# A change to a kernel

A Trainium2 kernel in Tile. Each change is traced through the code before it is run; then its result is given, and at the end why.

## The kernel

This version passes the check below. Parts that the changes do not touch are left out, as marked.

~~~python
from contextlib import ExitStack
import concourse.bass as bass
import concourse.tile as tile
from concourse import mybir
from concourse._compat import with_exitstack
F32 = mybir.dt.float32
AF = mybir.ActivationFunctionType
ALU = mybir.AluOpType
AX = mybir.AxisListType
PSUM = bass.MemoryType.PSUM
P = 128
KT = 2
TB = 512
NCH = TB // P
TA = 256
NCA = TA // P
EPS = 1e-5
C_ID, C_CAUS, C_MEAN, C_NH, C_HM, C_HM2, C_WIN, C_END = 0, 128, 256, 384, 512, 520, 536, 792
V_C = 0
V_A = 4
VA = {"bq": 0, "bk": 2, "bo": 4, "g1": 6, "b1": 8, "g2": 10, "b2": 12, "bf1": 14, "bf2": 22}
VA_N = 24
V_F = V_A + 3 * VA_N
# ... lines 24 to 30 stand in the diff
    x_in = t["x"]
    B, S, D = x_in.shape
    NB = S // TB
    LA = t["Wq"].shape[0]
    DFF = t["W1"].shape[2]
    NF = DFF // P
    LF = t["wqkv"].shape[0]
    INNER = t["wo"].shape[1]
    HID = t["w2"].shape[1]
    NH = 8
    const = ctx.enter_context(tc.tile_pool(name="const", bufs=1))
    xdram = ctx.enter_context(tc.tile_pool(name="xdram", bufs=1, space=bass.MemoryType.DRAM))
    cst = const.tile([P, C_END], F32, name="cst")
    nc.sync.dma_start(cst, t["consts"])
    vec = const.tile([P, V_END], F32, name="vec")
    nc.sync.dma_start(vec, t["vecs"])
    ident = cst[:, C_ID : C_ID + P]
    caus = cst[:, C_CAUS : C_CAUS + P]
    mean_w = cst[:, C_MEAN : C_MEAN + P]
# ... lines 50 to 52 left out
    win = cst[:, C_WIN : C_WIN + 256]
    eps_t = const.tile([P, 1], F32, name="eps_t")
    nc.gpsimd.memset(eps_t, EPS)
    mhalf = const.tile([P, 16], F32, name="mhalf")
    nc.gpsimd.memset(mhalf, -0.5)
    mod = const.tile([P, 6, KT, B], F32, name="mod")
    omt = const.tile([P, LA, 8, 2, 8], F32, name="omt")
    bvb = const.tile([P, LA, D], F32, name="bvb")
    nc.gpsimd.dma_start(bvb, t["bv"].partition_broadcast(P))
    R_G0, R_B0, R_GE, R_BE = 0, B, 2 * B, 3 * B
    R_G1 = 4 * B
    R_B1, R_G2, R_B2 = R_G1 + LA, R_G1 + 2 * LA, R_G1 + 3 * LA - 1
    NROW = R_G1 + 4 * LA - 2
    nc.scalar.preload_act_table_set("natural_log_exp_and_others")
    def by_readiness(chains):
        live, now = [[at, i, g] for i, (g, at) in enumerate(chains)], 0.0
        while live:
            e = min(live)
            step = next(e[2], None)
            if step is None:
                live.remove(e)
# ... lines 74 to 123 stand in the diff
            for b in range(B)
            for n in range(NB)
        }
    xmid = parked("x", [P, NCH, D])
    hmid = parked("h", [P, KT, TB])
    with ExitStack() as c1:
        wp = c1.enter_context(tc.tile_pool(name="wA", bufs=1))
        psum = c1.enter_context(tc.tile_pool(name="psA", bufs=1, space=PSUM))
        brow = wp.tile([P, NROW, D], F32, name="brow")
        def mm_tile(name):
            return psum.tile([P, TB], F32, tag="mm", name=name, bufs=2)
        with tc.tile_pool(name="pro", bufs=1) as pro:
            wmod = pro.tile([P, KT, 6 * D], F32, name="wmod")
            nc.scalar.dma_start(wmod, t["wmod"].rearrange("(k p) n -> p k n", p=P))
            om_rep = pro.tile([P, LA, 8], F32, name="om_rep")
            for h in range(8):
                nc.gpsimd.dma_start(om_rep[16 * h : 16 * h + 16], t["omega"].rearrange("l d m -> d l m"))
            W = {}
            for l in range(LA):
                for n, (name, kts, width) in enumerate(
                    (("Wq", KT, D), ("Wk", KT, D), ("Wv", KT, D), ("Wo", KT, D), ("W1", KT, DFF), ("W2", NF, D))
                ):
                    w = wp.tile([P, kts, width], F32, name=f"{name}{l}")
# ... lines 147 to 150 left out
            cv = vec[:, V_C : V_C + KT * B]
            sg = pro.tile([P, KT * B], F32, name="sg")
            nc.scalar.activation(sg, cv, AF.Exp, scale=-1.0)
            nc.vector.tensor_scalar(sg, sg, 1.0, None, ALU.add)
            nc.vector.reciprocal(sg, sg)
            nc.vector.tensor_tensor(sg, sg, cv, ALU.mult)
            pm = mm_tile("pm")
            for m in range(6 * KT):
                for kt in range(KT):
                    nc.tensor.matmul(
                        pm[:, m * B : (m + 1) * B],
                        wmod[:, kt, m * P : (m + 1) * P],
                        sg[:, kt * B : (kt + 1) * B],
# ... lines 164 to 166 left out
            nc.vector.tensor_copy(mod.rearrange("p a k b -> p (a k b)"), pm[:, : 6 * KT * B])
            for i in (1, 4):
                nc.vector.tensor_scalar(mod[:, i], mod[:, i], 1.0, None, ALU.add)
            for i in (2, 5):
                sgn = pro.tile([P, KT, B], F32, name=f"sgn{i}")
                nc.vector.tensor_scalar(sgn, mod[:, i], 0.0, 2.0, ALU.is_ge, ALU.mult)
                nc.vector.tensor_scalar(sgn, sgn, -1.0, None, ALU.add)
                neg = pro.tile([P, KT, B], F32, name=f"neg{i}")
                nc.vector.tensor_scalar(neg, mod[:, i], -1.0, None, ALU.mult)
                nc.vector.tensor_tensor(neg, neg, mod[:, i], ALU.max)
                nc.vector.tensor_scalar(neg, neg, 0.25, None, ALU.max)
                nc.vector.tensor_tensor(mod[:, i], sgn, neg, ALU.mult)
            cols = pro.tile([P, NROW, KT], F32, name="cols")
            def col(i, *parts):
                op = parts[2] if len(parts) > 2 else ALU.add
                if len(parts) == 1:
                    nc.vector.tensor_copy(cols[:, i, :], parts[0])
                else:
                    nc.vector.tensor_tensor(cols[:, i, :], parts[0], parts[1], op)
            def va(l, name):
                o = V_A + l * VA_N + VA[name]
                return vec[:, o : o + KT]
# ... lines 189 to 191 left out
            for l in range(LA - 1):
                col(R_G2 + l, va(l, "g2"))
                col(R_B2 + l, va(l, "b2"), va(l + 1, "bo"))
# ... lines 195 to 199 left out
            for i in range(0, NROW, 2):
# ... lines 201 to 207 left out
                tp = mm_tile("rowtp").rearrange("p (a c) -> p a c", c=P)
# ... lines 209 to 219 left out
        work = c1.enter_context(tc.tile_pool(name="workA", bufs=2))
        rp = c1.enter_context(tc.tile_pool(name="rA", bufs=2))
        fp = c1.enter_context(tc.tile_pool(name="featA", bufs=2))
        sp = c1.enter_context(tc.tile_pool(name="smallA", bufs=2))
        def normed(src):
# ... lines 225 to 229 left out
            rs = sp.tile([P, NCA], F32, tag="rs", name="rs")
# ... lines 231 to 238 left out
        def turned(dn, dst, gain, bias):
            tp = mm_tile("ntp").rearrange("p (k c) -> p k c", k=KT)
            for kt in range(KT):
                for c in range(NCA):
                    nc.tensor.transpose(
                        tp[:, kt, c * P : (c + 1) * P], dn[:, c, kt * P : (kt + 1) * P], ident
                    )
            for kt in range(KT):
                nc.scalar.activation(dst[:, kt, :], tp[:, kt, :], AF.Identity, bias=bias(kt), scale=gain(kt))
        def scaled(dn, gi, bi, plus=None):
            r = work.tile([P, NCA, D], F32, tag="res", name="res", bufs=5)
            add = brow[:, bi, :].unsqueeze(1).to_broadcast([P, NCA, D])
            if plus is not None:
                nc.gpsimd.tensor_tensor(plus, plus, add, ALU.add)
                add = plus
# ... lines 254 to 260 left out
        par = rp.tile([P, 2], F32, tag="par", name="par", bufs=1)
        nc.vector.tensor_reduce(par, hmask.rearrange("p (i q) -> p q i", q=2), AX.X, ALU.add)
        vpads = [
            rp.tile([P, NCA, 8, 4, 16], F32, tag=f"vp{i}", name=f"vp{i}", bufs=1) for i in range(2)
# ... lines 265 to 267 left out
        turn = [0]
        def favor_layer(b, n, l, h, hres):
            va = V_A + l * VA_N
            def v(name, i=0):
                return vec[:, va + VA[name] + i : va + VA[name] + i + 1]
            om = omt[:, l].rearrange("p h s m -> p (h s m)")
            xs, xq = {}, {}
            for wn, bn in (("Wq", "bq"), ("Wk", "bk")):
                pq = mm_tile("pq").rearrange("p (g c) -> p g c", g=KT)
# ... lines 277 to 344 left out
            def scores(c):
                cs = slice(c * P, (c + 1) * P)
                scs = [psum.tile([P, KT, 2, P], F32, tag="sc", name="sc", bufs=4) for _ in range(4)]
                for g in range(KT):
                    for i in range(4):
                        rs_ = slice(32 * i, 32 * i + 32)
# ... lines 351 to 376 left out
            sm = sp.tile([P, NCA, KT, P], F32, tag="sum", name="sum", bufs=1)
# ... lines 378 to 386 left out
            else:
                half = sp.tile([P, KT, P], F32, tag="stm", name="sth")
# ... lines 389 to 405 left out
            rr = sp.tile([P, NCA * KT, P], F32, tag="rr", name="rr", bufs=1)
# ... lines 407 to 412 left out
            for c in range(NCA):
                cs = slice(c * P, (c + 1) * P)
                st = states[c]
                for g in range(KT):
                    if st is not None:
                        nc.tensor.matmul(
                            nd[:, g, cs], st[:, g, :], qf[:, g, cs], start=True, stop=False,
                            skip_group_check=True,
                        )
                    for q in range(2):
                        for i in range(4):
                            nc.tensor.matmul(
# ... lines 425 to 429 left out
                                skip_group_check=True,
# ... lines 431 to 435 left out
            rt = mm_tile("rt").rearrange("p (g c) -> p g c", g=KT)
# ... lines 437 to 439 left out
            rb = fp.tile([P, KT, TA], F32, tag="rb", name="rb", bufs=1)
# ... lines 441 to 445 left out
            po = mm_tile("po").rearrange("p (c d) -> p c d", c=NCA)
            for c in range(NCA):
# ... lines 448 to 455 left out
                nc.vector.tensor_tensor(s[:, c, :], po[:, c, :], hres[:, c, :], ALU.add)
            dn = normed(s)
            yield 1.8, 4.5
            h1 = hp.tile([P, KT, TA], F32, tag="h1", name="h1", bufs=2)
            turned(dn, h1, lambda k: v("g1", k), lambda k: v("b1", k))
            hres = scaled(dn, R_G1 + l, R_B1 + l)
            yield 0.5, 1.3
            acc = psum.tile([P, NCA, D], F32, tag="acc", name="acc", bufs=1)
            fr = {}
            for f in range(NF + 1):
                if f < NF:
                    pf = psum.tile([P, TA], F32, tag="sc", name="pf", bufs=4)
# ... lines 468 to 476 left out
                    nc.scalar.activation(fr[f], pf, AF.Relu, bias=v("bf1", f))
                if f > 0:
                    for c in range(NCA):
                        nc.tensor.matmul(
                            acc[:, c, :],
# ... lines 482 to 485 left out
                            skip_group_check=True,
                        )
                if f == 0:
                    yield 0.9, 0.6
                elif f < NF:
                    yield 1.8, 0.0
            s = work.tile([P, NCA, D], F32, tag="s", name="s2")
            for c in range(NCA):
                nc.vector.tensor_tensor(s[:, c, :], acc[:, c, :], hres[:, c, :], ALU.add)
            dn = normed(s)
            yield 0.9, 4.5
# ... lines 497 to 499 left out
            turned(dn, h2, lambda k: v("g2", k), lambda k: v("b2", k))
            hres = scaled(dn, R_G2 + l, R_B2 + l)
            yield 0.5, 1.3
            return h2, hres
        def favor_stack(b):
            for n in range(S // TA):
                xin = work.tile([P, NCA, D], F32, tag="xin", name="xin")
# ... lines 507 to 510 left out
                yield 0.0, 5.0
                h = hp.tile([P, KT, TA], F32, tag="h", name="h0")
                turned(dn, h, lambda k: mod[:, 1, k, b : b + 1], lambda k: mod[:, 0, k, b : b + 1])
                hres = scaled(dn, R_G0 + b, R_B0 + b)
                yield 0.5, 1.3
                for l in range(LA):
                    h, hres = yield from favor_layer(b, n, l, h, hres)
                x1 = scaled(h, R_GE + b, R_BE + b, xin)
                at = n * NCA % NCH
                blk = b, n * TA // TB
                nc.sync.dma_start(xmid[blk][:, at : at + NCA, :], x1)
                dn = normed(x1)
                yield 0.0, 9.0
                hm = hp.tile([P, KT, TA], F32, tag="hm", name="hm", bufs=1)
                turned(dn, hm, lambda k: mod[:, 4, k, b : b + 1], lambda k: mod[:, 3, k, b : b + 1])
                nc.sync.dma_start(hmid[blk][:, :, at * P : at * P + TA], hm)
# ... lines 527 to 537 stand in the diff
            return psum.tile([P, TB], F32, tag="mm", name=name, bufs=2)
        def new_stream(b, n, before):
            s = strm.tile([P, 2 * TB + 1], F32, tag="s", name=f"s_{b}_{n}")
            if before is None:
                nc.gpsimd.memset(s[:, TB : TB + 1], 0.0)
            else:
                nc.gpsimd.tensor_copy(s[:, TB : TB + 1], before[:, 2 * TB : 2 * TB + 1])
# ... lines 545 to 843 stand in the diff
    "Wk": "L0_attn_Wk",
    "Wv": "L0_attn_Wv",
    "Wo": "L0_attn_Wo",
    "W1": "L0_attn_W1",
    "W2": "L0_attn_W2",
    "bv": "L0_attn_bv",
    "omega": "L0_attn_omega",
    "wmod": "L0_wmod",
    "wqkv": "L0_ffn_wqkv",
    "wo": "L0_ffn_wo",
    "w1": "L0_ffn_w1",
    "w2": "L0_ffn_w2",
    "q_scale": "L0_ffn_q_scale",
    "k_scale": "L0_ffn_k_scale",
}
def _consts():
# ... lines 860 to 872 left out
def _rope(S, dh=64, window=128):
    import numpy as np
    f = np.float32
    half = np.arange(0, dh, 2, dtype=f)
    inv = f(1.0) / np.power(f(10000.0), half / f(dh))
    pos = np.arange(S, dtype=f)
    fr = pos[:, None] * inv[None, :]
    fr = np.concatenate([fr, fr], -1)
    base = (half + f(0.4 * dh)) / f(1.4 * dh)
    power = (pos - f(S // 2)) / f(window // 2)
    scale = np.power(base[None, :], power[:, None])
    scale = np.concatenate([scale, scale], -1)
    sgn = np.where(np.arange(dh) < dh // 2, f(-1.0), f(1.0))
    out = []
    for v in (np.cos(fr), np.sin(fr) * sgn):
        qk = np.stack([v * scale * f(8.0), v / scale], 1).astype(f)
        out.append(np.ascontiguousarray(qk.reshape(S // P, P, 2, dh).transpose(1, 0, 2, 3)))
    return out
def _vecs(inp):
# ... lines 892 to 898 left out
    for kt in range(KT):
        for b in range(c.shape[0]):
            v[:, V_C + kt * c.shape[0] + b] = c[b, kt * P : (kt + 1) * P]
    names = {
        "bq": "bq", "bk": "bk", "bo": "bo", "g1": "ln1_g", "b1": "ln1_b",
        "g2": "ln2_g", "b2": "ln2_b", "bf1": "bf1", "bf2": "bf2",
    }
    for l in range(3):
        for n, src in names.items():
            put(V_A + l * VA_N + VA[n], inp["L0_attn_" + src][l])
    for l in range(2):
        o = V_F + l * VF_N
        put(o + VF["lg"], inp["L0_ffn_ln_g"][l])
        put(o + VF["lb"], inp["L0_ffn_ln_b"][l])
# ... lines 913 to 918 left out
def kernel(**inputs):
# ... lines 920 to 932 left out
    shape = inp["L0_attn_x"].shape
# ... lines 934 to 938 left out
~~~

## The check

Each version is built for the chip and then run in the instruction-level simulator with its race detector on. The run must end, and the outputs must be finite and agree with the reference within bounds. A version can fail by a data race, a semaphore race, a deadlock, NaN or inf, wrong values, a read of memory that it has not written, or a refusal by the build. The simulator fills memory that was never written with NaN and refuses most reads of bytes that still belong to an earlier tile. Tile gives a tile its slot at its first write; tiles of one tag take their slots in the order in which the code first writes them, while other ready work may be reordered; a deadlock over slots is found when the kernel is built. The race detector takes semaphore waits and drains, with what follows from them, as order. Queue order serves between TensorE's matmuls and transposes, except in the row-tile case below; on another engine it does not order a compute instruction's write after an earlier compute instruction's read, whatever the distance. It also counts as data races, when nothing orders them, two engines on one PSUM bank and 32-partition quadrant, reads included; two matmuls from different row tiles of one tiling mode into one bank and quadrant; and two Pool instructions in which different Q7 cores both read or both write the same 16 partitions, the cores being counted from each operand's start partition. A wait on an engine's compute instruction covers its earlier compute instructions. Most reads of SBUF or PSUM bytes last written under another tensor's name are refused, padding included.

## Change 1, to the kernel above

~~~diff
--- before.py
+++ after.py
@@ -24,7 +24,7 @@
 VF = {"lg": 0, "lb": 2, "b1a": 4, "b1g": 10, "b2": 16}
 VF_N = 18
 V_END = V_F + 2 * VF_N
-HID_CH = [114] * 5 + [112]
+HID_CH = [128] * 5 + [42]
 @with_exitstack
 def block_kernel(ctx: ExitStack, tc: tile.TileContext, t: dict, out: bass.AP):
     nc = tc.nc
@@ -74,50 +74,18 @@
                 continue
             now = max(now, e[0]) + step[0]
             e[0] = now + step[1]
-    def pipelined(chains, lag):
-        chains, live = iter(chains), []
-        while True:
-            if not live or (len(live) == 1 and live[0][1] >= lag):
-                g = next(chains, None)
-                if g is not None:
-                    live.append([g, 0])
-                elif not live:
-                    return
+    def woven(chains):
+        chains, live, newest = iter(chains), [], None
+        coming = next(chains, None)
+        while coming or live:
+            if coming and (newest is None or newest not in live or newest[1] >= coming[1]):
+                newest = [coming[0], 0]
+                live.append(newest)
+                coming = next(chains, None)
             for e in list(live):
                 e[1] += 1
                 if next(e[0], live) is live:
                     live.remove(e)
-    def staggered(chains, lag):
-        chains, live, turn = iter(chains), [], 0
-        while True:
-            if turn % lag == 0:
-                g = next(chains, None)
-                if g is not None:
-                    live.append(g)
-            if not live:
-                return
-            turn += 1
-            live = [g for g in live if next(g, live) is not live]
-    def layer_norm(src, dst, gain, bias, psum_tile, work, rpool):
-        n = src.shape[2]
-        def mean_of(v, name):
-            m = psum_tile(name)[:, :n]
-            for kt in range(KT):
-                nc.tensor.matmul(m, mean_w, v[:, kt, :], start=(kt == 0), stop=(kt == KT - 1))
-            return m
-        mean = mean_of(src, "mean")
-        d = work.tile([P, KT, n], F32, tag="w4", name="ln_d")
-        nc.vector.tensor_tensor(d, src, mean.unsqueeze(1).to_broadcast([P, KT, n]), ALU.subtract)
-        sq = work.tile([P, KT, n], F32, tag="w4", name="ln_sq")
-        nc.scalar.activation(sq, d, AF.Square)
-        yield
-        var = mean_of(sq, "var")
-        rs = rpool.tile([P, n], F32, tag="rs", name="ln_rs")
-        nc.scalar.activation(rs, var, AF.Ln, bias=eps_t)
-        nc.scalar.activation(rs, rs, AF.Exp, scale=-0.5)
-        nc.vector.tensor_tensor(d, d, rs.unsqueeze(1).to_broadcast([P, KT, n]), ALU.mult)
-        for kt in range(KT):
-            nc.vector.tensor_scalar(dst[kt], d[:, kt, :], gain(kt), bias(kt), ALU.mult, ALU.add)
     def parked(name, shape):
         return {
             (b, n): xdram.tile(shape, F32, tag=f"{name}{b}{n}", name=f"{name}{b}{n}")
@@ -527,11 +495,9 @@
                 yield 0.5, 0.0
         by_readiness([(favor_stack(0), 0.0), (favor_stack(1), 22.0)])
     with ExitStack() as c2:
-        strm = c2.enter_context(tc.tile_pool(name="strm", bufs=B * NB + 1))
-        hnp = c2.enter_context(tc.tile_pool(name="hn", bufs=2))
+        strm = c2.enter_context(tc.tile_pool(name="strm", bufs=2 * B * NB))
         wp = c2.enter_context(tc.tile_pool(name="wF", bufs=1))
         work = c2.enter_context(tc.tile_pool(name="workF", bufs=8))
-        rp = c2.enter_context(tc.tile_pool(name="rF", bufs=2))
         ap_ = c2.enter_context(tc.tile_pool(name="attF", bufs=2))
         psum = c2.enter_context(tc.tile_pool(name="psF", bufs=1, space=PSUM))
         def mm2(name):
@@ -545,299 +511,381 @@
             return s
         def rows(s):
             return [s[:, :TB], s[:, TB + 1 :]]
-        cur = {}
-        for n in range(NB):
-            for b in range(B):
-                s = new_stream(b, n, cur.get((b, n - 1)))
+        entry = {}
+        for b in range(B):
+            for n in range(NB):
+                s = new_stream(b, n, entry.get((b, n - 1)))
                 for kt in range(KT):
                     nc.sync.dma_start(rows(s)[kt], hmid[b, n][:, kt, :])
-                cur[b, n] = s
-        for l in range(LF):
-            vf = V_F + l * VF_N
-            def v(name, i=0, rows_=P, vf=vf):
-                return vec[:rows_, vf + VF[name] + i : vf + VF[name] + i + 1]
+                entry[b, n] = s
+        nt = S // P
+        NFH = len(HID_CH)
+        def load_attn(l):
             wqkv = wp.tile([P, KT, 3 * INNER], F32, tag="wqkv", name="wqkv")
             nc.sync.dma_start(wqkv, t["wqkv"][l].rearrange("(k p) n -> p k n", p=P))
-            wo = wp.tile([P, INNER // P, D], F32, tag="wo", name="wo")
-            nc.scalar.dma_start(wo, t["wo"][l].rearrange("(k p) n -> p k n", p=P))
-            rc = wp.tile([P, S // P, 2, 64], F32, tag="rc", name="rc")
+            rsn = wp.tile([P, nt, 2, 64], F32, tag="rsn", name="rsn")
+            nc.scalar.dma_start(rsn, t["rope_s"])
+            rc = wp.tile([P, nt, 2, 64], F32, tag="rc", name="rc")
             nc.sync.dma_start(rc, t["rope_c"])
-            rsn = wp.tile([P, S // P, 2, 64], F32, tag="rsn", name="rsn")
-            nc.scalar.dma_start(rsn, t["rope_s"])
             qks = wp.tile([P, 2, 64], F32, tag="qks", name="qks")
             nc.gpsimd.dma_start(qks[:, 0, :], t["q_scale"][l].partition_broadcast(P))
             nc.gpsimd.dma_start(qks[:, 1, :], t["k_scale"][l].partition_broadcast(P))
-            w1 = wp.tile([P, KT, 2 * HID], F32, tag="w1", name="w1")
-            nc.sync.dma_start(w1, t["w1"][l].rearrange("(k p) n -> p k n", p=P))
-            w2 = wp.tile([HID_CH[0], len(HID_CH), D], F32, tag="w2", name="w2")
-            nfull = HID_CH[0] * (len(HID_CH) - 1)
-            nc.scalar.dma_start(
-                w2[:, : len(HID_CH) - 1, :],
-                t["w2"][l, :nfull, :].rearrange("(k p) n -> p k n", p=HID_CH[0]),
-            )
-            nc.scalar.dma_start(w2[: HID_CH[-1], len(HID_CH) - 1, :], t["w2"][l, nfull:, :])
-            nt = S // P
-            nc.vector.tensor_tensor(rc, rc, qks.unsqueeze(1).to_broadcast([P, nt, 2, 64]), ALU.mult)
+            wo = wp.tile([P, INNER // P, D], F32, tag="wo", name="wo")
+            nc.scalar.dma_start(wo, t["wo"][l].rearrange("(k p) n -> p k n", p=P))
+            return wqkv, rc, rsn, qks, wo
+        def scale_tables(rc, rsn, qks):
             for hf in range(2):
-                nc.vector.tensor_tensor(
+                nc.gpsimd.tensor_tensor(
                     rsn[:, :, :, 32 * hf : 32 * hf + 32],
                     rsn[:, :, :, 32 * hf : 32 * hf + 32],
                     qks[:, :, 32 * (1 - hf) : 32 * (1 - hf) + 32].unsqueeze(1).to_broadcast([P, nt, 2, 32]),
                     ALU.mult,
                 )
-            keys, vals, mid = {}, {}, {}
-            def attn_tile(b, n, c):
-                s = cur[b, n]
-                ti = n * NCH + c
-                qk = work.tile([P, 2, NH, 64], F32, tag="w4", name="qk")
-                vt = ap_.tile([P, INNER], F32, tag="v", name="vt", bufs=5)
-                def project(i):
-                    pq = mm2("pqkv")
+            nc.vector.tensor_tensor(rc, rc, qks.unsqueeze(1).to_broadcast([P, nt, 2, 64]), ALU.mult)
+        AW, GW = HID_CH[0] * (NFH - 1), HID_CH[-1]
+        G_AT = 64
+        def load_mlp(l):
+            w1 = wp.tile([P, KT, 2 * AW + G_AT + GW], F32, tag="w1", name="w1")
+            src = t["w1"][l].rearrange("(k p) n -> p k n", p=P)
+            nc.gpsimd.memset(w1[:, :, 2 * AW + GW : 2 * AW + G_AT], 0.0)
+            for dst, at, w in (
+                (0, 0, AW), (AW, HID, AW), (2 * AW, AW, GW), (2 * AW + G_AT, HID + AW, GW)
+            ):
+                nc.sync.dma_start(w1[:, :, dst : dst + w], src[:, :, at : at + w])
+            w2 = wp.tile([P, NFH, D], F32, tag="w2", name="w2")
+            nc.scalar.dma_start(
+                w2[:, : NFH - 1, :], t["w2"][l, :AW, :].rearrange("(k p) n -> p k n", p=P)
+            )
+            nc.scalar.dma_start(w2[:GW, NFH - 1, :], t["w2"][l, AW:, :])
+            return w1, w2
+        win_r = wp.tile([P, 2 * P], F32, name="win_r")
+        for i in range(2):
+            nc.gpsimd.tensor_copy(win_r[:, i * P : (i + 1) * P], win[:, (1 - i) * P : (2 - i) * P])
+        attn_w = {0: load_attn(0)}
+        mlp_w = {0: load_mlp(0)}
+        scale_tables(*attn_w[0][1:4])
+        streams = [entry, {}]
+        mids = [{}, {}]
+        keys, vals = {}, {}
+        def v(l, name, i=0, rows_=P):
+            o = V_F + l * VF_N + VF[name] + i
+            return vec[:rows_, o : o + 1]
+        def attn_tile(l, b, n, c):
+            cur, mid = streams[l], mids[l]
+            wqkv, rc, rsn, _, wo = attn_w[l]
+            if l > 0 and (b, n, c) == (0, 1, 0):
+                mlp_w[l] = load_mlp(l)
+            s = cur[b, n]
+            ti = n * NCH + c
+            qk = work.tile([P, 2, NH, 64], F32, tag="w4", name="qk")
+            vt = ap_.tile([P, INNER], F32, tag="v", name="vt", bufs=5)
+            def project(i):
+                pq = mm2("pqkv")
+                for kt in range(KT):
+                    nc.tensor.matmul(
+                        pq,
+                        s[:, kt * TB + c * P : kt * TB + (c + 1) * P],
+                        wqkv[:, kt, i * INNER : (i + 1) * INNER],
+                        start=(kt == 0),
+                        stop=(kt == KT - 1),
+                    )
+                nc.scalar.copy(vt if i == 2 else qk[:, i].rearrange("p h d -> p (h d)"), pq)
+            project(0)
+            yield
+            project(1)
+            rot = work.tile([P, 2, NH, 64], F32, tag="w4", name="rot")
+            for hf in range(2):
+                lo, hi = 32 * hf, 32 * (1 - hf)
+                nc.gpsimd.tensor_tensor(
+                    rot[:, :, :, lo : lo + 32],
+                    qk[:, :, :, hi : hi + 32],
+                    rsn[:, ti, :, lo : lo + 32].unsqueeze(2).to_broadcast([P, 2, NH, 32]),
+                    ALU.mult,
+                )
+            sq = work.tile([P, 2 * NH, 64], F32, tag="w4", name="sq")
+            nc.scalar.activation(sq, qk.rearrange("p i h d -> p (i h) d"), AF.Square)
+            ss = ap_.tile([P, 2 * NH], F32, tag="ss", name="ss")
+            nc.vector.tensor_reduce(ss, sq, AX.X, ALU.add)
+            nc.vector.tensor_scalar(ss, ss, 1e-24, None, ALU.max)
+            nc.gpsimd.tensor_tensor(ss, ss, mhalf, ALU.pow)
+            yield
+            project(2)
+            nc.vector.tensor_tensor(
+                qk, qk, rc[:, ti].unsqueeze(2).to_broadcast([P, 2, NH, 64]), ALU.mult
+            )
+            nc.gpsimd.tensor_tensor(qk, qk, rot, ALU.add)
+            yield
+            qk3 = qk.rearrange("p i h d -> p (i h) d")
+            nc.vector.tensor_tensor(qk3, qk3, ss.unsqueeze(2).to_broadcast([P, 2 * NH, 64]), ALU.mult)
+            yield
+            yield
+            if ti == 0:
+                keys[l, b] = ap_.tile([P, NH // 2, 4, P], F32, tag="kT", name="kT", bufs=1)
+            kT = keys[l, b]
+            qT = ap_.tile([P, NH // 2, P], F32, tag="qT", name="qT")
+            for i in range(2):
+                tp = psum.tile([P, NH // 2, P], F32, tag="tr", name="tp", bufs=3)
+                flat = qk[:, i].rearrange("p h d -> p (h d)")
+                for pr in range(NH // 2):
+                    nc.tensor.transpose(tp[:, pr, :], flat[:, pr * P : (pr + 1) * P], ident)
+                if i == 0:
+                    nc.scalar.copy(qT, tp)
+                else:
+                    nc.vector.tensor_copy(kT[:, :, ti % 4, :], tp)
+            vals[l, b, ti] = vt
+            nj = 1 if ti == 0 else 2
+            kw = nj * P
+            at = ti % 4
+            if nj == 1:
+                around, slots, wm = [ti], slice(0, 1), win[:, P:]
+            elif at == 0:
+                around, slots, wm = [ti, ti - 1], slice(0, 4, 3), win_r
+            else:
+                around, slots, wm = [ti - 1, ti], slice(at - 1, at + 1), win
+            yield
+            mx = ap_.tile([P, NH], F32, tag="mx", name="mx")
+            sm = ap_.tile([P, NH], F32, tag="sum", name="sum")
+            probs = []
+            for hg in range(2):
+                pm = work.tile([P, 4, kw], F32, tag="w4", name="pm")
+                probs.append(pm)
+                sp_ = psum.tile([P, 2, TB], F32, tag="sim", name="sim", bufs=1)
+                for pp in range(2):
+                    pr = 2 * hg + pp
+                    for par in range(2):
+                        rs_ = slice(64 * par, 64 * par + 64)
+                        nc.tensor.matmul(
+                            sp_[:, par, pp * 256 : pp * 256 + kw],
+                            qT[rs_, pr, :],
+                            kT[rs_, pr, slots, :],
+                            start=True,
+                            stop=True,
+                        )
+                for pp in range(2):
+                    for par in range(2):
+                        hd = 4 * hg + 2 * pp + par
+                        nc.vector.tensor_tensor_reduce(
+                            pm[:, hd - 4 * hg, :],
+                            sp_[:, par, pp * 256 : pp * 256 + kw],
+                            wm,
+                            1.0,
+                            -3e38,
+                            ALU.add,
+                            ALU.max,
+                            mx[:, hd : hd + 1],
+                        )
+                h4 = slice(4 * hg, 4 * hg + 4)
+                nc.vector.tensor_scalar(mx[:, h4], mx[:, h4], -1.0, None, ALU.mult)
+                for hd in range(4 * hg, 4 * hg + 4):
+                    nc.scalar.activation(
+                        pm[:, hd - 4 * hg, :],
+                        pm[:, hd - 4 * hg, :],
+                        AF.Exp,
+                        bias=mx[:, hd : hd + 1],
+                        accum_out=sm[:, hd : hd + 1],
+                    )
+                yield
+            def turned(pr):
+                tp = psum.tile([P, 2, nj, P], F32, tag="tr", name="ptp", bufs=3)
+                for u in range(2):
+                    for j in range(nj):
+                        nc.tensor.transpose(
+                            tp[:, u, j, :],
+                            probs[pr // 2][:, 2 * (pr % 2) + u, j * P : (j + 1) * P],
+                            ident,
+                        )
+                pT = ap_.tile([P, 2, nj, P], F32, tag="pT", name="pT", bufs=4)
+                if pr % 2:
+                    nc.vector.tensor_copy(pT, tp)
+                else:
+                    nc.scalar.copy(pT, tp)
+                return pT
+            av = psum.tile([P, NH // 2, P], F32, tag="av", name="av", bufs=1)
+            def weigh(pr, pT):
+                for j in range(nj):
+                    for u in range(2):
+                        hd = 2 * pr + u
+                        nc.tensor.matmul(
+                            av[64 * u : 64 * u + 64, pr, :],
+                            vals[l, b, around[j]][:, hd * 64 : (hd + 1) * 64],
+                            pT[:, u, j, :],
+                            start=(j == 0),
+                            stop=(j == nj - 1),
+                            skip_group_check=True,
+                        )
+            pT = [turned(0), turned(1)]
+            yield
+            for pr in range(2):
+                weigh(pr, pT[pr])
+            pT = [turned(2), turned(3)]
+            nc.vector.reciprocal(sm, sm)
+            rr = ap_.tile([P, NH, 64], F32, tag="rr", name="rr", bufs=1)
+            nc.gpsimd.tensor_copy(rr, sm.unsqueeze(2).to_broadcast([P, NH, 64]))
+            yield
+            for pr in range(2, 4):
+                weigh(pr, pT[pr - 2])
+            rt = psum.tile([P, NH // 2, P], F32, tag="tr", name="rt", bufs=3)
+            for k in range(NH // 2):
+                nc.tensor.transpose(
+                    rt[:, k, :], rr[:, 2 * k : 2 * k + 2, :].rearrange("p h d -> p (h d)"), ident
+                )
+            rb = ap_.tile([P, NH // 2, P], F32, tag="rb", name="rb", bufs=1)
+            nc.scalar.copy(rb, rt)
+            oT = ap_.tile([P, NH // 2, P], F32, tag="oT", name="oT")
+            nc.vector.tensor_tensor(oT, av, rb, ALU.mult)
+            yield
+            yield
+            po = mm2("po2")[:, : KT * P].rearrange("p (m c) -> p m c", m=KT)
+            for m in range(KT):
+                for k in range(INNER // P):
+                    nc.tensor.matmul(
+                        po[:, m, :],
+                        wo[:, k, m * P : (m + 1) * P],
+                        oT[:, k, :],
+                        start=(k == 0),
+                        stop=(k == INNER // P - 1),
+                    )
+            if c == 0:
+                mid[b, n] = new_stream(b, n, mid.get((b, n - 1)))
+            y = mid[b, n]
+            cs = slice(c * P, (c + 1) * P)
+            for m in range(KT):
+                nc.vector.tensor_tensor(rows(y)[m][:, cs], po[:, m, :], rows(s)[m][:, cs], ALU.add)
+            yield
+            src = y[:, : 2 * TB].rearrange("p (k c) -> p k c", k=KT)[:, :, cs]
+            def mean_of(a, name):
+                both = ap_.tile([P, P], F32, tag="both", name="both")
+                nc.gpsimd.tensor_tensor(both, a[:, 0, :], a[:, 1, :], ALU.add)
+                m = mm2(name)[:, :P]
+                nc.tensor.matmul(m, mean_w, both, start=True, stop=True)
+                return m
+            mean = mean_of(src, "mean")
+            yield
+            d = ap_.tile([P, KT, P], F32, tag="ln_d", name="ln_d")
+            nc.vector.tensor_tensor(d, src, mean.unsqueeze(1).to_broadcast([P, KT, P]), ALU.subtract)
+            sq2 = ap_.tile([P, KT, P], F32, tag="ln_sq", name="ln_sq")
+            nc.scalar.activation(sq2, d, AF.Square)
+            yield
+            var = mean_of(sq2, "var")
+            yield
+            rs = ap_.tile([P, P], F32, tag="rs", name="ln_rs")
+            nc.scalar.activation(rs, var, AF.Ln, bias=eps_t)
+            nc.scalar.activation(rs, rs, AF.Exp, scale=-0.5)
+            nc.vector.tensor_tensor(d, d, rs.unsqueeze(1).to_broadcast([P, KT, P]), ALU.mult)
+            for kt in range(KT):
+                nc.scalar.activation(
+                    s[:, kt * TB + c * P : kt * TB + (c + 1) * P],
+                    d[:, kt, :],
+                    AF.Identity,
+                    bias=v(l, "lb", kt),
+                    scale=v(l, "lg", kt),
+                )
+        def finish_block(l, b, n, acc):
+            y = mids[l][b, n]
+            last = l == LF - 1
+            if not last:
+                nxt = streams[l + 1]
+                z = new_stream(b, n, nxt.get((b, n - 1)))
+                zr = rows(z)
+                nxt[b, n] = z
+            else:
+                z = work.tile([P, KT, TB], F32, tag="w4", name="z")
+                zr = [z[:, 0, :], z[:, 1, :]]
+            for m in range(KT):
+                nc.vector.scalar_tensor_tensor(
+                    zr[m], acc[:, m, :], v(l, "b2", m), rows(y)[m], ALU.add, ALU.add
+                )
+            if last:
+                xt = work.tile([P, NCH, D], F32, tag="w4", name="xl")
+                nc.sync.dma_start(xt, xmid[b, n])
+                for m in range(KT):
+                    nc.scalar.activation(zr[m], zr[m], AF.Identity, scale=mod[:, 5, m, b : b + 1])
+                return zr, xt
+        def write_block(b, n, zr, xt):
+            res = work.tile([P, NCH, D], F32, tag="w4", name="res")
+            for c2_ in range(NCH // 2):
+                tp = psum.tile([P, 2, D], F32, tag="tr", name="ztp", bufs=3)
+                for u in range(2):
+                    c = 2 * c2_ + u
+                    for m in range(KT):
+                        nc.tensor.transpose(
+                            tp[:, u, m * P : (m + 1) * P], zr[m][:, c * P : (c + 1) * P], ident
+                        )
+                half = slice(2 * c2_, 2 * c2_ + 2)
+                nc.vector.tensor_tensor(res[:, half, :], tp, xt[:, half, :], ALU.add)
+            nc.sync.dma_start(
+                out[b, n * TB : (n + 1) * TB, :].rearrange("(c p) d -> p c d", p=P), res
+            )
+        def mlp(l):
+            w1, w2 = mlp_w[l]
+            tiles = [(b, n, f) for b in range(B) for n in range(NB) for f in range(NFH)]
+            ge, ready = {}, None
+            for i, (b, n, f) in enumerate(tiles):
+                if l + 1 < LF and i == NFH:
+                    attn_w[l + 1] = load_attn(l + 1)
+                if l + 1 < LF and i == 3 * NFH:
+                    scale_tables(*attn_w[l + 1][1:4])
+                hb, w = streams[l][b, n], HID_CH[f]
+                pg = psum.tile([P, TB], F32, tag="tr", name="pg", bufs=3)
+                if f < NFH - 1:
+                    pa = mm2("pa")
+                    parts = ((pg, AW + f * P, P), (pa, f * P, P))
+                    gate = pg
+                else:
+                    pa = pg
+                    parts = ((pg, 2 * AW, G_AT + GW),)
+                    gate = pg[G_AT : G_AT + w, :]
+                for pt, off, m in parts:
                     for kt in range(KT):
                         nc.tensor.matmul(
-                            pq,
-                            s[:, kt * TB + c * P : kt * TB + (c + 1) * P],
-                            wqkv[:, kt, i * INNER : (i + 1) * INNER],
+                            pt[:m, :],
+                            w1[:, kt, off : off + m],
+                            hb[:, kt * TB : (kt + 1) * TB],
                             start=(kt == 0),
                             stop=(kt == KT - 1),
                         )
-                    nc.scalar.copy(vt if i == 2 else qk[:, i].rearrange("p h d -> p (h d)"), pq)
-                project(0)
+                ge[i] = ap_.tile([P, TB], F32, tag="pT", name="ge", bufs=4)
+                nc.scalar.activation(ge[i][:w, :], gate, AF.Gelu, bias=v(l, "b1g", f, w))
+                nc.vector.scalar_tensor_tensor(
+                    ge[i][:w, :], pa[:w, :], v(l, "b1a", f, w), ge[i][:w, :], ALU.add, ALU.mult
+                )
+                if ready:
+                    write_block(*ready)
+                    ready = None
+                if i > 0:
+                    ready = second(l, i - 1, tiles[i - 1], ge.pop(i - 1), w2)
                 yield
-                project(1)
-                rot = work.tile([P, 2, NH, 64], F32, tag="w4", name="rot")
-                for hf in range(2):
-                    lo, hi = 32 * hf, 32 * (1 - hf)
-                    nc.gpsimd.tensor_tensor(
-                        rot[:, :, :, lo : lo + 32],
-                        qk[:, :, :, hi : hi + 32],
-                        rsn[:, ti, :, lo : lo + 32].unsqueeze(2).to_broadcast([P, 2, NH, 32]),
-                        ALU.mult,
-                    )
-                sq = work.tile([P, 2 * NH, 64], F32, tag="w4", name="sq")
-                nc.scalar.activation(sq, qk.rearrange("p i h d -> p (i h) d"), AF.Square)
-                ss = ap_.tile([P, 2 * NH], F32, tag="ss", name="ss")
-                nc.vector.tensor_reduce(ss, sq, AX.X, ALU.add)
-                nc.vector.tensor_scalar(ss, ss, 1e-24, None, ALU.max)
-                nc.gpsimd.tensor_tensor(ss, ss, mhalf, ALU.pow)
+            ready = second(l, len(tiles) - 1, tiles[-1], ge.pop(len(tiles) - 1), w2)
+            if ready:
                 yield
-                project(2)
-                nc.vector.tensor_tensor(
-                    qk, qk, rc[:, ti].unsqueeze(2).to_broadcast([P, 2, NH, 64]), ALU.mult
-                )
-                nc.gpsimd.tensor_tensor(qk, qk, rot, ALU.add)
-                yield
-                qk3 = qk.rearrange("p i h d -> p (i h) d")
-                nc.vector.tensor_tensor(qk3, qk3, ss.unsqueeze(2).to_broadcast([P, 2 * NH, 64]), ALU.mult)
-                yield
-                yield
-                if ti == 0:
-                    keys[b] = ap_.tile([P, NH // 2, S], F32, tag="kT", name="kT", bufs=1)
-                kT = keys[b]
-                qT = ap_.tile([P, NH // 2, P], F32, tag="qT", name="qT")
-                for i in range(2):
-                    tp = psum.tile([P, NH // 2, P], F32, tag="tr", name="tp", bufs=3)
-                    flat = qk[:, i].rearrange("p h d -> p (h d)")
-                    for pr in range(NH // 2):
-                        nc.tensor.transpose(tp[:, pr, :], flat[:, pr * P : (pr + 1) * P], ident)
-                    if i == 0:
-                        nc.scalar.copy(qT, tp)
-                    else:
-                        nc.vector.tensor_copy(kT[:, :, ti * P : (ti + 1) * P], tp)
-                vals[b, ti] = vt
-                nj = 1 if ti == 0 else 2
-                kw = nj * P
-                k0 = (ti + 1 - nj) * P
-                wm = win[:, 256 - kw :]
-                yield
-                mx = ap_.tile([P, NH], F32, tag="mx", name="mx")
-                sm = ap_.tile([P, NH], F32, tag="sum", name="sum")
-                probs = []
-                for hg in range(2):
-                    pm = work.tile([P, 4, kw], F32, tag="w4", name="pm")
-                    probs.append(pm)
-                    sp_ = psum.tile([P, 2, TB], F32, tag="sim", name="sim", bufs=1)
-                    for pp in range(2):
-                        pr = 2 * hg + pp
-                        for par in range(2):
-                            rs_ = slice(64 * par, 64 * par + 64)
-                            nc.tensor.matmul(
-                                sp_[:, par, pp * 256 : pp * 256 + kw],
-                                qT[rs_, pr, :],
-                                kT[rs_, pr, k0 : k0 + kw],
-                                start=True,
-                                stop=True,
-                            )
-                    for pp in range(2):
-                        for par in range(2):
-                            hd = 4 * hg + 2 * pp + par
-                            nc.vector.tensor_tensor_reduce(
-                                pm[:, hd - 4 * hg, :],
-                                sp_[:, par, pp * 256 : pp * 256 + kw],
-                                wm,
-                                1.0,
-                                -3e38,
-                                ALU.add,
-                                ALU.max,
-                                mx[:, hd : hd + 1],
-                            )
-                    h4 = slice(4 * hg, 4 * hg + 4)
-                    nc.vector.tensor_scalar(mx[:, h4], mx[:, h4], -1.0, None, ALU.mult)
-                    for hd in range(4 * hg, 4 * hg + 4):
-                        nc.scalar.activation(
-                            pm[:, hd - 4 * hg, :],
-                            pm[:, hd - 4 * hg, :],
-                            AF.Exp,
-                            bias=mx[:, hd : hd + 1],
-                            accum_out=sm[:, hd : hd + 1],
-                        )
-                    yield
-                def turned(pr):
-                    tp = psum.tile([P, 2, nj, P], F32, tag="tr", name="ptp", bufs=3)
-                    for u in range(2):
-                        for j in range(nj):
-                            nc.tensor.transpose(
-                                tp[:, u, j, :],
-                                probs[pr // 2][:, 2 * (pr % 2) + u, j * P : (j + 1) * P],
-                                ident,
-                            )
-                    pT = ap_.tile([P, 2, nj, P], F32, tag="pT", name="pT", bufs=4)
-                    if pr % 2:
-                        nc.vector.tensor_copy(pT, tp)
-                    else:
-                        nc.scalar.copy(pT, tp)
-                    return pT
-                av = psum.tile([P, NH // 2, P], F32, tag="av", name="av", bufs=1)
-                def weigh(pr, pT):
-                    for j in range(nj):
-                        for u in range(2):
-                            hd = 2 * pr + u
-                            nc.tensor.matmul(
-                                av[64 * u : 64 * u + 64, pr, :],
-                                vals[b, ti + 1 - nj + j][:, hd * 64 : (hd + 1) * 64],
-                                pT[:, u, j, :],
-                                start=(j == 0),
-                                stop=(j == nj - 1),
-                                skip_group_check=True,
-                            )
-                pT = [turned(0), turned(1)]
-                yield
-                for pr in range(2):
-                    weigh(pr, pT[pr])
-                pT = [turned(2), turned(3)]
-                nc.vector.reciprocal(sm, sm)
-                rr = ap_.tile([P, NH, 64], F32, tag="rr", name="rr", bufs=1)
-                nc.gpsimd.tensor_copy(rr, sm.unsqueeze(2).to_broadcast([P, NH, 64]))
-                yield
-                for pr in range(2, 4):
-                    weigh(pr, pT[pr - 2])
-                rt = psum.tile([P, NH // 2, P], F32, tag="tr", name="rt", bufs=3)
-                for k in range(NH // 2):
-                    nc.tensor.transpose(
-                        rt[:, k, :], rr[:, 2 * k : 2 * k + 2, :].rearrange("p h d -> p (h d)"), ident
-                    )
-                rb = ap_.tile([P, NH // 2, P], F32, tag="rb", name="rb", bufs=1)
-                nc.scalar.copy(rb, rt)
-                oT = ap_.tile([P, NH // 2, P], F32, tag="oT", name="oT")
-                nc.vector.tensor_tensor(oT, av, rb, ALU.mult)
-                yield
-                yield
-                po = mm2("po2")[:, : KT * P].rearrange("p (m c) -> p m c", m=KT)
-                for m in range(KT):
-                    for k in range(INNER // P):
-                        nc.tensor.matmul(
-                            po[:, m, :],
-                            wo[:, k, m * P : (m + 1) * P],
-                            oT[:, k, :],
-                            start=(k == 0),
-                            stop=(k == INNER // P - 1),
-                        )
-                if c == 0:
-                    mid[b, n] = new_stream(b, n, mid.get((b, n - 1)))
-                y = mid[b, n]
-                cs = slice(c * P, (c + 1) * P)
-                for m in range(KT):
-                    nc.vector.tensor_tensor(rows(y)[m][:, cs], po[:, m, :], rows(s)[m][:, cs], ALU.add)
-            staggered([attn_tile(b, n, c) for b in range(B) for n in range(NB) for c in range(NCH)], 4)
-            nxt = {}
-            def mlp_block(b, n):
-                y = mid[b, n]
-                hb = hnp.tile([P, KT, TB], F32, tag="hn", name="hn")
-                yield from layer_norm(
-                    y[:, : 2 * TB].rearrange("p (k c) -> p k c", k=KT),
-                    [hb[:, 0, :], hb[:, 1, :]],
-                    lambda k: v("lg", k),
-                    lambda k: v("lb", k),
-                    mm2,
-                    work,
-                    rp,
-                )
-                yield
-                acc = psum.tile([P, KT, TB], F32, tag="sim", name="acc", bufs=1)
-                ge = {}
-                for f in range(len(HID_CH) + 1):
-                    if f < len(HID_CH):
-                        w, o = HID_CH[f], f * HID_CH[0]
-                        pg = psum.tile([P, TB], F32, tag="tr", name="pg", bufs=3)
-                        pa = mm2("pa")
-                        for pt, off in ((pg, HID + o), (pa, o)):
-                            for kt in range(KT):
-                                nc.tensor.matmul(
-                                    pt[:w, :],
-                                    w1[:, kt, off : off + w],
-                                    hb[:, kt, :],
-                                    start=(kt == 0),
-                                    stop=(kt == KT - 1),
-                                )
-                        ge[f] = ap_.tile([HID_CH[0], TB], F32, tag="pT", name="ge", bufs=4)
-                        nc.scalar.activation(ge[f][:w, :], pg[:w, :], AF.Gelu, bias=v("b1g", f, w))
-                        nc.vector.scalar_tensor_tensor(
-                            ge[f][:w, :], pa[:w, :], v("b1a", f, w), ge[f][:w, :], ALU.add, ALU.mult
-                        )
-                    if f > 0:
-                        w = HID_CH[f - 1]
-                        for m in range(KT):
-                            nc.tensor.matmul(
-                                acc[:, m, :],
-                                w2[:w, f - 1, m * P : (m + 1) * P],
-                                ge[f - 1][:w, :],
-                                start=(f == 1),
-                                stop=(f == len(HID_CH)),
-                            )
-                    yield
-                last = l == LF - 1
-                if not last:
-                    z = new_stream(b, n, nxt.get((b, n - 1)))
-                    zr = rows(z)
-                else:
-                    z = work.tile([P, KT, TB], F32, tag="w4", name="z")
-                    zr = [z[:, 0, :], z[:, 1, :]]
-                for m in range(KT):
-                    nc.vector.scalar_tensor_tensor(
-                        zr[m], acc[:, m, :], v("b2", m), rows(y)[m], ALU.add, ALU.add
-                    )
-                nxt[b, n] = z
-                if last:
-                    xt = work.tile([P, NCH, D], F32, tag="w4", name="xl")
-                    nc.sync.dma_start(xt, xmid[b, n])
-                    for m in range(KT):
-                        nc.scalar.activation(zr[m], zr[m], AF.Identity, scale=mod[:, 5, m, b : b + 1])
-                    res = work.tile([P, NCH, D], F32, tag="w4", name="res")
-                    for c2_ in range(NCH // 2):
-                        tp = psum.tile([P, 2, D], F32, tag="tr", name="ztp", bufs=3)
-                        for u in range(2):
-                            c = 2 * c2_ + u
-                            for m in range(KT):
-                                nc.tensor.transpose(
-                                    tp[:, u, m * P : (m + 1) * P], zr[m][:, c * P : (c + 1) * P], ident
-                                )
-                        half = slice(2 * c2_, 2 * c2_ + 2)
-                        nc.vector.tensor_tensor(res[:, half, :], tp, xt[:, half, :], ALU.add)
-                    nc.sync.dma_start(
-                        out[b, n * TB : (n + 1) * TB, :].rearrange("(c p) d -> p c d", p=P), res
-                    )
-            pipelined([mlp_block(b, n) for b in range(B) for n in range(NB)], 6)
-            cur = nxt
+                write_block(*ready)
+        accs = [None]
+        def second(l, i, tile_, g, w2):
+            b, n, f = tile_
+            w = HID_CH[f]
+            if f == 0:
+                accs[0] = psum.tile([P, KT, TB], F32, tag="sim", name="acc", bufs=1)
+            acc = accs[0]
+            for m in range(KT):
+                nc.tensor.matmul(
+                    acc[:, m, :],
+                    w2[:w, f, m * P : (m + 1) * P],
+                    g[:w, :],
+                    start=(f == 0),
+                    stop=(f == NFH - 1),
+                )
+            if f == NFH - 1:
+                done = finish_block(l, b, n, acc)
+                return done and (b, n, *done)
+        chains = []
+        for l in range(LF):
+            for b in range(B):
+                for n in range(NB):
+                    for c in range(NCH):
+                        first = l > 0 and (b, n, c) == (0, 0, 0)
+                        chains.append((attn_tile(l, b, n, c), 46 if first else 4))
+            chains.append((mlp(l), 11))
+        woven(chains)
 _PLAIN = {
     "x": "L0_attn_x",
     "Wq": "L0_attn_Wq",
~~~

### Trace

1. Hunks in order.
 - `HID_CH` goes from `[114] * 5 + [112]` to `[128] * 5 + [42]`; both sum to 682.
 - `pipelined`, `staggered` and `layer_norm` go; `woven` comes.
 - `strm` has `2 * B * NB` slots; pools `hn` and `rF` are dropped.
 - Entry streams load b-major. Weights load through `load_attn`/`load_mlp`, and `w1` has a new column layout.
 - `win_r` is new. `kT` becomes a ring of 4 slots.
 - Layer norm moves into `attn_tile`, writing into `s` in place. `mlp` is one chain with deferred `write_block`.

2. Schedule. `attn_tile` segments by its yields: 1–3 project, 4 scale, 5 empty, 6 keys, 7–8 scores, 9–11 weigh, 12 empty, 13 `po`, 14 `mean`, 15 `d`/`sq2`, 16 `var`, 17 the write to `s`. With lag 4, rounds run segments (17,13,9,5,1), (14,10,6,2), (15,11,7,3), (16,12,8,4), oldest first.

3. Do two `mm` banks suffice when `mean` and `var` are held over a yield? In round (14,10,6,2) `mean` is live and then `pq`: two. Round (15,…,3) reads `mean` before `pq` of segment 3. `var` is held alone in (16,12,8,4) and read first in the next round, ahead of `po` and `pq`. With `mlp` beside the last tile, `pa` is drawn and read within one step, so the count stays at two. The traced order is itself realizable.

4. Other PSUM tags: mm 2 + tr 3 + `sim` 2 banks + `av` 1 = 8. `acc` shares `sim`. `mlp(0)` starts at the last tile's segment 12, past segments 7–8. Layer 1's first tile starts after 46 steps or after `mlp` has ended. With B*NB = 8 there are 48 tiles, so steps 47–49 meet segments 1–3, which draw no `sim`. With B*NB = 4, `mlp` is over before that tile starts. No tile of `sim` waits on itself.

5. Is the in-place write into `s` safe? Tile c writes row 0 columns cP..cP+127 and `TB + cP` .. `TB + (c+1)P - 1`. Its own projections read just those, in segments 1–3. Its residual reads `TB+1+cP` .. `TB+(c+1)P`, in segment 13. Tile c-1's residual reads up to `TB+cP`, four rounds earlier. Tile c+1 projects from `TB+(c+1)P`, untouched. Column `2 * TB`, the carry source, is never overwritten: c=3 stops at 2TB-1. Write-after-read edges are made per tile access, so the traced order holds.

6. Is `src` written when read? For c it needs `TB+cP` .. of `y`. c=0 uses the carry from `new_stream`; with n>0 that is `before[:, 2*TB]`, written by tile (n-1, c=3) in its segment 13, four rounds earlier. For c=2, column TB+256 came from tile 1. All are written first.

7. Stream slots: entry 8 and mids 8 fill 16 when NB=4. `z` (b,n) is first written in `finish_block`, after the f=5 matmuls that are the last reads of `hb` for that block, so the matching entry slot is free. Layer 1's `mid` reuses layer 0's, whose last reads are in `finish_block` and the next block's carry copy. The same counting holds for NB=2.

8. Weights with one slot. `load_attn(1)` runs at `i == NFH`, step 7. The last tile reads `wo` in segment 13 = `mlp` step 2 and ends at step 6. `load_mlp(1)` runs at tile (1; 0,1,0), the fifth of layer 1, long after `mlp(0)` ends. `attn_w[1]` exists before layer 1 starts, and `scale_tables` comes at i = 18, before its first use.

9. `w1` columns: 0–639 a; 640–1279 from 682..1321, gate; 1280–1321 from 640..681; 1322–1343 zeroed by the memset; 1344–1385 from 1322..1363. The width is 1280+64+42 = 1386, filled completely. The last chunk reads 106 columns from 1280: a in rows 0–41, gate in rows 64–105. `gate = pg[G_AT : G_AT + w, :]` matches. ACT reads partitions 64–105 of PSUM and writes 0–41 of SBUF, with bias on 0–41. Both starts are quadrant starts; the Trainium skill states no equality rule between ScalarE input and output partitions. VectorE then reads one PSUM input and `ge`, which is legal and ordered by `ge`.

10. `w2[:w, f]`: f=5 reads 42 rows, just those loaded by `w2[:GW, NFH - 1, :]`. Each `acc[:, m, :]` has its own bank, so `start` at f=0 clears only that group, which fits the zero region rule in the Trainium skill's PSUM page. K=42 starts at row 0 like K=128, so it is no second row tile of one mode. The bias columns for the new chunks come from `_vecs`, whose deciding lines are left out.

11. Key ring. ti=4: at=0, `around` = [4,3], `slots` 0 and 3, mask `win_r`, whose first half is `win[:, P:2P]` (current) and second half `win[:, 0:P]` (previous). Scores, probabilities and `vals[l, b, around[j]]` share this order. ti=5: slots 0,1 with [4,5] and `win`. ti=0: slot 0 only. Slot 0 is rewritten in segment 6 of ti=4; its last readers, the scores of ti=1, are past. For b=1 the new `kT` is written in segment 6 while b=0's last tile is at segment 10. The moving operand is now [64,2,128] against an output of 256 columns: equal element counts, and the step stays within a partition. Whether the builder wants equal ranks is not printed.

12. Space, taking S=2048 as the larger case. const about 8388; strm 16×4128 = 66048; wF 12288+4096+8192+8192+512+11088+6144+1024 = 51536; workF 32768; attF 10240+128+8192+4096+128+8192+2048+2048+4096+1024+2048+2048+1024 = 45312. The sum is about 204052 of about 212,800 bytes, some 8.5 KiB free.

13. Do the remaining tags hold? `v` lives from segment 3 to the next tile's 11, at most four of five slots. `ln_d` lives 15–17, with one new tile each four rounds. `ge` needs two of four, and `pT` is past when `mlp` starts. In `mlp(1)` `z` and `xt` cross one yield, then `write_block` adds `res`: three of eight `w4`.

14. Pool work added: `both`, `rsn` scaling, `win_r`, memset. All operands are in SBUF and start at partition 0, so the cores stay on their own 16 partitions. `second` returns None unless the last layer ends a block, and the final `ready` is written after the loop.

15. Weighing. No printed line yields a fault. The riskiest new access is the in-place norm output into `s`, closed by the one-column offset between `rows(s)[1]` and `TB + c*P` and by the four-round lag. The remaining doubt is the hidden bias packing, the 3-D moving operand and the partition 64-to-0 activation. The forecast is that the check is passed.

Verdict before the run: it passes the check (chance of passing: 82 in 100).

### Result

The version passed the check. It also gave the right result on a Trainium2 chip.

## Why change 1 passed

A near version read memory that it had not written, or went out of bounds:

~~~text
RuntimeError: Attempt to read data for sbuf tensor w1_14427 (id: 2579) accessed memory that's potentially conflicting with
  - xin_12574 (line 474, id: 2244)
~~~

From that version to this one:

~~~diff
--- before.py
+++ after.py
@@ -546,5 +546,5 @@
         G_AT = 64
         def load_mlp(l):
-            w1 = wp.tile([P, KT, 2 * AW + P], F32, tag="w1", name="w1")
+            w1 = wp.tile([P, KT, 2 * AW + G_AT + GW], F32, tag="w1", name="w1")
             src = t["w1"][l].rearrange("(k p) n -> p k n", p=P)
             nc.gpsimd.memset(w1[:, :, 2 * AW + GW : 2 * AW + G_AT], 0.0)
@@ -830,15 +830,15 @@
                 if f < NFH - 1:
                     pa = mm2("pa")
-                    parts = ((pg, AW + f * P), (pa, f * P))
+                    parts = ((pg, AW + f * P, P), (pa, f * P, P))
                     gate = pg
                 else:
                     pa = pg
-                    parts = ((pg, 2 * AW),)
+                    parts = ((pg, 2 * AW, G_AT + GW),)
                     gate = pg[G_AT : G_AT + w, :]
-                for pt, off in parts:
+                for pt, off, m in parts:
                     for kt in range(KT):
                         nc.tensor.matmul(
-                            pt,
-                            w1[:, kt, off : off + P],
+                            pt[:m, :],
+                            w1[:, kt, off : off + m],
                             hb[:, kt * TB : (kt + 1) * TB],
                             start=(kt == 0),
~~~

The place most easily broken is the packed last chunk of `w1`. Its tile is `2 * AW + G_AT + GW` = 1386 columns wide. The four DMAs fill 0–639, 640–1279, 1280–1321 and 1344–1385, and the memset of `2 * AW + GW : 2 * AW + G_AT` fills 1322–1343, so every column is written. The last chunk's matmul takes `G_AT + GW` = 106 columns from 1280 and stops at 1386, the tile's end.

The near version made the tile `2 * AW + P` = 1408 wide and always read `w1[:, kt, off : off + P]`, so its last chunk read 1280–1407. Columns 1386–1407, 22 per `kt`, had no writer in that tile. Those bytes were last written under another name, and the message says so: the read of `w1_14427` met `xin_12574`, a tile of the earlier phase. The message names the two tensors, not the instruction; the differing lines make the last chunk's stationary read the likely one.

The deciding rule, that most reads of bytes last written under another tensor's name are refused, comes from the check and the message. The values concerned would reach only output partitions 106–127 of `pg`, which `gate` (64–105) and `pa[:w, :]` (0–41) never read.

The trace in hindsight. Step 9 decided it: it counted 1386 columns, "filled completely", and the 106-column read. Step 6 says "For c=2, column TB+256 came from tile 1"; `rows(y)[1]` starts at TB+1, so tile 1 writes TB+129 to TB+256, which is right, and "c=0 uses the carry from `new_stream`" with n>0 "written by tile (n-1, c=3) in its segment 13" also holds. Step 12's "wF" terms sum to 51536 and its total to 204052, also right. Step 7's "Stream slots: entry 8 and mids 8 fill 16 when NB=4" rests on shapes not printed. The pass settles the doubts on the 3-D moving operand, the bias packing and the activation from partitions 64–105 to 0–41.

To carry over. When weight columns are repacked with a gap, add up the column ranges that the DMAs and the memset write and compare them with the widest slice any matmul reads, including output rows nobody uses.
